# Second-layer PSUM placement, waits on the shared row bank, and when the diagonal blocks of the next tile are filled

A Trainium2 kernel in raw Bass, reviewed for correctness before it was run.

## The reference

~~~python
import numpy as np
import jax
import jax.numpy as jnp
def _softmax(x, axis=-1):
    return jax.nn.softmax(x, axis=axis)
def _gelu(x):
    return jax.nn.gelu(x, approximate=True)
def _silu(x):
    return jax.nn.silu(x)
def _sigmoid(x):
    return jax.nn.sigmoid(x)
def _layernorm(x, axis=-1, eps=1e-05):
    m = jnp.mean(x, axis=axis, keepdims=True)
    v = jnp.var(x, axis=axis, keepdims=True)
    return (x - m) / jnp.sqrt(v + eps)
def _scatter_add(tgt, idx, src, axis=0):
    return tgt.at[idx].add(src)
def _segment_sum(src, seg, n):
    return jax.ops.segment_sum(src, seg, n)
kernel_name = 'mk_dlrm_tower_d1_rec_r8_d1bef4'
def setup_inputs(seed: int=0):
    np.random.seed(seed)
    _w = jnp.asarray
    def _rec_inputs():
        import jax
        import jax.numpy as jnp
        _tk = jax.random.key(seed)
        dense_ctx = jax.random.normal(jax.random.fold_in(_tk, 190), (2048, 16), jnp.float32)
        ids = jnp.stack([jax.random.randint(jax.random.fold_in(_tk, 200 + f), (2048,), 0, v, jnp.int32) for f, v in enumerate([1250, 1250, 125000, 125000, 1000, 1250, 1250, 1000, 1250, 1000, 1250, 12500, 1250, 12500, 1250, 125000, 1250, 1250, 1250, 1000, 125000, 12500, 125000, 12500, 1000, 1250])], axis=1)
        tbl_0 = 0.05 * jax.random.normal(jax.random.fold_in(_tk, 500 + 0), (1250, 32), jnp.float32)
        tbl_1 = 0.05 * jax.random.normal(jax.random.fold_in(_tk, 500 + 1), (1250, 32), jnp.float32)
        tbl_2 = 0.05 * jax.random.normal(jax.random.fold_in(_tk, 500 + 2), (125000, 32), jnp.float32)
        tbl_3 = 0.05 * jax.random.normal(jax.random.fold_in(_tk, 500 + 3), (125000, 32), jnp.float32)
        tbl_4 = 0.05 * jax.random.normal(jax.random.fold_in(_tk, 500 + 4), (1000, 32), jnp.float32)
        tbl_5 = 0.05 * jax.random.normal(jax.random.fold_in(_tk, 500 + 5), (1250, 32), jnp.float32)
        tbl_6 = 0.05 * jax.random.normal(jax.random.fold_in(_tk, 500 + 6), (1250, 32), jnp.float32)
        tbl_7 = 0.05 * jax.random.normal(jax.random.fold_in(_tk, 500 + 7), (1000, 32), jnp.float32)
        tbl_8 = 0.05 * jax.random.normal(jax.random.fold_in(_tk, 500 + 8), (1250, 32), jnp.float32)
        tbl_9 = 0.05 * jax.random.normal(jax.random.fold_in(_tk, 500 + 9), (1000, 32), jnp.float32)
        tbl_10 = 0.05 * jax.random.normal(jax.random.fold_in(_tk, 500 + 10), (1250, 32), jnp.float32)
        tbl_11 = 0.05 * jax.random.normal(jax.random.fold_in(_tk, 500 + 11), (12500, 32), jnp.float32)
        tbl_12 = 0.05 * jax.random.normal(jax.random.fold_in(_tk, 500 + 12), (1250, 32), jnp.float32)
        tbl_13 = 0.05 * jax.random.normal(jax.random.fold_in(_tk, 500 + 13), (12500, 32), jnp.float32)
        tbl_14 = 0.05 * jax.random.normal(jax.random.fold_in(_tk, 500 + 14), (1250, 32), jnp.float32)
        tbl_15 = 0.05 * jax.random.normal(jax.random.fold_in(_tk, 500 + 15), (125000, 32), jnp.float32)
        tbl_16 = 0.05 * jax.random.normal(jax.random.fold_in(_tk, 500 + 16), (1250, 32), jnp.float32)
        tbl_17 = 0.05 * jax.random.normal(jax.random.fold_in(_tk, 500 + 17), (1250, 32), jnp.float32)
        tbl_18 = 0.05 * jax.random.normal(jax.random.fold_in(_tk, 500 + 18), (1250, 32), jnp.float32)
        tbl_19 = 0.05 * jax.random.normal(jax.random.fold_in(_tk, 500 + 19), (1000, 32), jnp.float32)
        tbl_20 = 0.05 * jax.random.normal(jax.random.fold_in(_tk, 500 + 20), (125000, 32), jnp.float32)
        tbl_21 = 0.05 * jax.random.normal(jax.random.fold_in(_tk, 500 + 21), (12500, 32), jnp.float32)
        tbl_22 = 0.05 * jax.random.normal(jax.random.fold_in(_tk, 500 + 22), (125000, 32), jnp.float32)
        tbl_23 = 0.05 * jax.random.normal(jax.random.fold_in(_tk, 500 + 23), (12500, 32), jnp.float32)
        tbl_24 = 0.05 * jax.random.normal(jax.random.fold_in(_tk, 500 + 24), (1000, 32), jnp.float32)
        tbl_25 = 0.05 * jax.random.normal(jax.random.fold_in(_tk, 500 + 25), (1250, 32), jnp.float32)
        _rk = jax.random.fold_in(_tk, 7)
        W_top1 = 0.0606339 * jax.random.normal(jax.random.fold_in(_tk, 801), (272, 512), jnp.float32)
        W_top2 = 0.0441942 * jax.random.normal(jax.random.fold_in(_tk, 802), (512, 256), jnp.float32)
        W_top3 = 0.0625 * jax.random.normal(jax.random.fold_in(_tk, 803), (256, 1), jnp.float32)
        b_top1 = jnp.zeros((512,), jnp.float32)
        b_top2 = jnp.zeros((256,), jnp.float32)
        return (dense_ctx, ids, tbl_0, tbl_1, tbl_2, tbl_3, tbl_4, tbl_5, tbl_6, tbl_7, tbl_8, tbl_9, tbl_10, tbl_11, tbl_12, tbl_13, tbl_14, tbl_15, tbl_16, tbl_17, tbl_18, tbl_19, tbl_20, tbl_21, tbl_22, tbl_23, tbl_24, tbl_25, W_top1, b_top1, W_top2, b_top2, W_top3)
    dense_ctx, ids, tbl_0, tbl_1, tbl_2, tbl_3, tbl_4, tbl_5, tbl_6, tbl_7, tbl_8, tbl_9, tbl_10, tbl_11, tbl_12, tbl_13, tbl_14, tbl_15, tbl_16, tbl_17, tbl_18, tbl_19, tbl_20, tbl_21, tbl_22, tbl_23, tbl_24, tbl_25, W_top1, b_top1, W_top2, b_top2, W_top3 = _rec_inputs()
    def _L0_rec_setup():
        import jax, jax.numpy as jnp
        import numpy as np
        M_FIELDS = 26
        H1 = 128
        H2 = 128
        BATCH = 256
        EMB_K = 32
        def _cin_layer(x_prev, x0, W, b):
            return jnp.einsum('bik,bjk,hij->bhk', x_prev, x0, W) + b[None, :, None]
        key = jax.random.key(seed)
        k0, k1, k2, k3, k4 = jax.random.split(key, 5)
        inputs = jax.random.normal(k0, (BATCH, M_FIELDS, EMB_K), dtype=jnp.float32)
        W1 = jax.random.normal(k1, (H1, M_FIELDS, M_FIELDS), dtype=jnp.float32) * 0.05
        b1 = jax.random.normal(k2, (H1,), dtype=jnp.float32) * 0.05
        W2 = jax.random.normal(k3, (H2, H1, M_FIELDS), dtype=jnp.float32) * 0.05
        b2 = jax.random.normal(k4, (H2,), dtype=jnp.float32) * 0.05
        return {'inputs': inputs, 'W1': W1, 'b1': b1, 'W2': W2, 'b2': b2}
    _L0_rec_all = _L0_rec_setup()
    _L0_rec_in = {k: v for k, v in _L0_rec_all.items() if k in ('W1', 'b1', 'W2', 'b2')}
    del _L0_rec_all
    return {'dense_ctx': dense_ctx, 'ids': ids, 'tbl_0': tbl_0, 'tbl_1': tbl_1, 'tbl_2': tbl_2, 'tbl_3': tbl_3, 'tbl_4': tbl_4, 'tbl_5': tbl_5, 'tbl_6': tbl_6, 'tbl_7': tbl_7, 'tbl_8': tbl_8, 'tbl_9': tbl_9, 'tbl_10': tbl_10, 'tbl_11': tbl_11, 'tbl_12': tbl_12, 'tbl_13': tbl_13, 'tbl_14': tbl_14, 'tbl_15': tbl_15, 'tbl_16': tbl_16, 'tbl_17': tbl_17, 'tbl_18': tbl_18, 'tbl_19': tbl_19, 'tbl_20': tbl_20, 'tbl_21': tbl_21, 'tbl_22': tbl_22, 'tbl_23': tbl_23, 'tbl_24': tbl_24, 'tbl_25': tbl_25, 'W_top1': W_top1, 'b_top1': b_top1, 'W_top2': W_top2, 'b_top2': b_top2, 'W_top3': W_top3, 'L0_rec_W1': _L0_rec_in['W1'], 'L0_rec_b1': _L0_rec_in['b1'], 'L0_rec_W2': _L0_rec_in['W2'], 'L0_rec_b2': _L0_rec_in['b2']}
def reference(dense_ctx, ids, tbl_0, tbl_1, tbl_2, tbl_3, tbl_4, tbl_5, tbl_6, tbl_7, tbl_8, tbl_9, tbl_10, tbl_11, tbl_12, tbl_13, tbl_14, tbl_15, tbl_16, tbl_17, tbl_18, tbl_19, tbl_20, tbl_21, tbl_22, tbl_23, tbl_24, tbl_25, W_top1, b_top1, W_top2, b_top2, W_top3, L0_rec_W1, L0_rec_b1, L0_rec_W2, L0_rec_b2):
    import jax
    import jax.numpy as jnp
    def _L0_rec_ref(inputs, W1, b1, W2, b2):
        import jax, jax.numpy as jnp
        import numpy as np
        M_FIELDS = 26
        H1 = 128
        H2 = 128
        BATCH = 256
        EMB_K = 32
        def _cin_layer(x_prev, x0, W, b):
            return jnp.einsum('bik,bjk,hij->bhk', x_prev, x0, W) + b[None, :, None]
        x1 = _cin_layer(inputs, inputs, W1, b1)
        x2 = _cin_layer(x1, inputs, W2, b2)
        res = jnp.concatenate([x1, x2], axis=1)
        return jnp.sum(res, axis=-1)
    e = jnp.stack([tbl_0[ids[:, 0]], tbl_1[ids[:, 1]], tbl_2[ids[:, 2]], tbl_3[ids[:, 3]], tbl_4[ids[:, 4]], tbl_5[ids[:, 5]], tbl_6[ids[:, 6]], tbl_7[ids[:, 7]], tbl_8[ids[:, 8]], tbl_9[ids[:, 9]], tbl_10[ids[:, 10]], tbl_11[ids[:, 11]], tbl_12[ids[:, 12]], tbl_13[ids[:, 13]], tbl_14[ids[:, 14]], tbl_15[ids[:, 15]], tbl_16[ids[:, 16]], tbl_17[ids[:, 17]], tbl_18[ids[:, 18]], tbl_19[ids[:, 19]], tbl_20[ids[:, 20]], tbl_21[ids[:, 21]], tbl_22[ids[:, 22]], tbl_23[ids[:, 23]], tbl_24[ids[:, 24]], tbl_25[ids[:, 25]]], axis=1)
    z = _L0_rec_ref(e, L0_rec_W1, L0_rec_b1, L0_rec_W2, L0_rec_b2)
    z = z.reshape(z.shape[0], -1)
    h = jnp.concatenate([z, dense_ctx], axis=1)
    h = jnp.maximum(h @ W_top1 + b_top1, 0.0)
    h = jnp.maximum(h @ W_top2 + b_top2, 0.0)
    y = h @ W_top3
    return y
_drawn_inputs = setup_inputs
def setup_inputs(seed=0):
    import zlib
    import numpy as np
    out = dict(_drawn_inputs(seed))
    spreads = {'b_top1': (0.0, 2.0), 'b_top2': (0.0, 0.8)}
    factors = {'tbl_0': 8.0,
     'tbl_1': 8.0,
     'tbl_2': 8.0,
     'tbl_3': 8.0,
     'tbl_4': 8.0,
     'tbl_5': 8.0,
     'tbl_6': 8.0,
     'tbl_7': 8.0,
     'tbl_8': 8.0,
     'tbl_9': 8.0,
     'tbl_10': 8.0,
     'tbl_11': 8.0,
     'tbl_12': 8.0,
     'tbl_13': 8.0,
     'tbl_14': 8.0,
     'tbl_15': 8.0,
     'tbl_16': 8.0,
     'tbl_17': 8.0,
     'tbl_18': 8.0,
     'tbl_19': 8.0,
     'tbl_20': 8.0,
     'tbl_21': 7.662,
     'tbl_22': 8.0,
     'tbl_23': 8.0,
     'tbl_24': 8.0,
     'tbl_25': 8.0,
     'L0_rec_W1': 8.0,
     'L0_rec_W2': 4.091,
     'dense_ctx': 5.559}
    for name, (base, spread) in spreads.items():
        noise = np.random.default_rng([zlib.crc32(name.encode()), seed]).standard_normal(out[name].shape)
        drawn = base * np.exp(spread * noise) if base else spread * noise
        out[name] = jnp.asarray(drawn.astype(out[name].dtype))
    for name, factor in factors.items():
        out[name] = (out[name] * factor).astype(out[name].dtype)
    return out
~~~

## The kernel before

This version deadlocked:

~~~text
DeadlockException: Deadlock detected!
simulate(): machine quiescent with 24 timeline(s) still parked — deadlock:
  core 0 I-1539: parked on SemWait { wait: SyncWait { sync_type: semaphore, id: 116, ant_name: Some("rows_full"), wait_mode: sem_ge_imm, wait_value: Some(4), wait_reg: None }, receive_overhead_ns: 7 }
  core 0 I-1540: parked on DeviceAcquire { device: Engine { engine: DVE, component: WAIT_STAGE }, role: OTHER, parts: DeviceParts { mask: 65535, mode: 0 } }
  core 0 I-1541: parked on DeviceAcquire { device: Engine { engine: DVE, component: WAIT_STAGE }, role: OTHER, parts: DeviceParts { mask: 65535, mode: 0 } }
  core 0 I-1543: parked on DeviceAcquire { device: Engine { engine: DVE, component: WAIT_STAGE }, role: OTHER, parts: DeviceParts { mask: 65535, mode: 0 } }
  core 0 I-2392: parked on SemWait { wait: SyncWait { sync_type: semaphore, id: 131, ant_name: Some("embT_ready"), wait_mode: sem_ge_imm, wait_value: Some(4), wait_reg: None }, receive_overhead_ns: 4 }
  core 0 I-303: parked on SemWait { wait: SyncWait { sync_type: semaphore, id: 136, ant_name: Some("t_full"), wait_mode: sem_ge_imm, wait_value: Some(14), wait_reg: None }, receive_overhead_ns: 8 }
  core 0 I-3428: parked on DeviceAcquire { device: Engine { engine: PE, component: WAIT_STAGE }, role: OTHER, parts: DeviceParts { mask: 65535, mode: 0 } }
[cut]
~~~

Parts that the change does not touch are left out, as marked.

~~~python
from contextlib import ExitStack
import concourse.bass as bass
from concourse import mybir
fp32 = mybir.dt.float32
int32 = mybir.dt.int32
bf16 = mybir.dt.bfloat16
fp32r = mybir.dt.float32r
ALU = mybir.AluOpType
ACT = mybir.ActivationFunctionType
NP = 128
B, F, K = 2048, 26, 32
H = 128
ND = 16
N1, N2 = 512, 256
TILES = B // NP
Q = NP // K
GROUPS = NP // Q
HALF = GROUPS // 2
UNIT = 2
UNITS = GROUPS // UNIT
BANK = 512
HF = F // 2
def tri(r):
    return r * (r + 1) // 2
NPAIR = tri(HF)
CONST = NPAIR
FIELD0 = 96
ROWS = FIELD0 + HF
ONE = F
TS = F + 1
LOW = 64
UPPER = CONST + 1 - LOW
SMALL = 7
TALL = 10
P28, N28 = 0, HF - 1
NU_LAST, MU_SMALL, MU_TALL = 0, 1, 1 + SMALL
P1, N1S = P28 + N28, 4
CROSS = [(0, 4), (4, 7), (7, 10), (10, 13)]
ONE_UPPER = [(1, 3), (2, 3)]
NPACK = P1 + N1S
KP = 96 + UPPER
V_ONE, V_P1 = 0, 1
V_OTHER = V_P1 + N1S
V_OWN = V_OTHER + HF
V_P28 = V_OWN + HF - SMALL
NV = V_P28 + N28
PARTS = 3
SHORTS = 10
PER_BANK = 5
PACED = 11
def short_fields(rows):
    return sorted(range(F), key=lambda f: rows[f])[:SHORTS]
def build(nc, dense_ctx, ids, short_ids, tables, W_top1, b_top1, W_top2, b_top2, W_top3, W1, b1, W2, b2, out):
    ctx = ExitStack()
    with ctx:
        def sb(name, shape, dt=fp32):
            return ctx.enter_context(nc.sbuf_tensor(name, shape, dt))
        def sem(name):
            return ctx.enter_context(nc.semaphore(name))
        SHORT = short_fields([table.shape[0] for table in tables])
        short_rows_of = [tables[f].shape[0] for f in SHORT]
        SIZES = sorted(set(short_rows_of))
        CHUNK = max(n for n in range(1, NP + 1) if all(size % n == 0 for size in SIZES))
        CHUNKS = [size // CHUNK for size in SIZES]
        OF_SIZE = [[o for o in range(SHORTS) if short_rows_of[o] == size] for size in SIZES]
        FIRST_CHUNK = [sum(rows // CHUNK for rows in short_rows_of[:o]) for o in range(SHORTS + 1)]
        ALL_CHUNKS = FIRST_CHUNK[SHORTS]
        assert all(short_rows_of[o] <= short_rows_of[o + 1] for o in range(SHORTS - 1))
        BY_CHUNK = [min(o for o in range(SHORTS) if short_rows_of[o] > c * CHUNK) for c in range(CHUNKS[-1])]
        ONEHOT_AT = [sum(SHORTS - BY_CHUNK[d] for d in range(c)) for c in range(CHUNKS[-1] + 1)]
        BY_FIELD = sorted(SHORT)
        ROW_PARTS = [BY_FIELD[j:j + PER_BANK] for j in range(0, SHORTS, PER_BANK)]
        idx = sb("idx", [NP, TILES * F], int32)
        emb = [sb(f"emb{n}", [NP, F * K]) for n in range(2)]
        embT = [sb(f"embT{n}", [NP, GROUPS, F]) for n in range(2)]
        diag = sb("diag", [NP, GROUPS, Q, F + 1])
        PAIRS_SIZE, PACK_SIZE = 2 * HALF * 2 * ROWS, NPACK * NP
        work = sb("work", [NP, PAIRS_SIZE + PACK_SIZE])
        pairs = work[:, 0:PAIRS_SIZE].rearrange("p (n g c x) -> p n g c x", n=2, g=HALF, c=2)
        packs = work[:, PAIRS_SIZE:PAIRS_SIZE + PACK_SIZE].rearrange("p (s b) -> p s b", s=NPACK)
        t_area = sb("t_area", [NP, 2 * 2 * TS * NP])
        tsum = t_area[:, :].rearrange("p (n s b) -> p n s b", n=2, s=2 * TS)
        v = sb("v", [NP, NV, H])
        ident = sb("ident", [NP, NP])
        top1_hi, top1_lo = (sb(f"top1_{part}", [NP, 2, N1], fp32r) for part in ("hi", "lo"))
        top1d = sb("top1d", [3 * K, N1 + N2], fp32r)
        top2_hi, top2_lo = (sb(f"top2_{part}", [NP, N1 // NP, N2], fp32r) for part in ("hi", "lo"))
        top3 = sb("top3", [NP, N2])
        b2k = sb("b2k", [NP, 1])
        denseT = sb("denseT", [3 * K, B], fp32r)
        z_hi, z_lo = (sb(f"z_{part}", [NP, 2, 2, NP], fp32r) for part in ("hi", "lo"))
        h1_hi, h1_lo = (sb(f"h1_{part}", [NP, N1], fp32r) for part in ("hi", "lo"))
        y = sb("y", [NP, TILES])
        zero = sb("zero", [NP, 1])
        table_parts = sb("table_parts", [CHUNK, ALL_CHUNKS, PARTS, K], bf16)
        ids_all = sb("ids_all", [CHUNK, SHORTS, NP], int32)
        ids_left = sb("ids_left", [CHUNK, SHORTS, NP], bf16)
        onehot_area = sb("onehot", [NP, ALL_CHUNKS * NP], bf16)
        onehot = onehot_area[0:CHUNK, :].rearrange("p (j b) -> p j b", b=NP)
        first_row_int, first_row = sb("first_row_int", [NP, len(SIZES)], int32), sb("first_row", [NP, len(SIZES)])
        moved = work[:, 0:F * F * HF].rearrange("p (c x y z) -> p c x y z", c=2, x=HF, y=F)
        assert F * F * HF <= PAIRS_SIZE + PACK_SIZE
        T_SIZE = 2 * TS * NP
        cut = [0, 0]
        def part_of_tsum(n, size):
            cut[n] += size
            assert cut[n] <= T_SIZE
            return t_area[:, n * T_SIZE + cut[n] - size:n * T_SIZE + cut[n]]
        w2raw = part_of_tsum(0, H * F).rearrange("p (i m) -> p i m", m=F)
        w1raw = part_of_tsum(0, F * F).rearrange("p (r c) -> p r c", c=F)
        w2T = part_of_tsum(1, F * H).rearrange("p (m h) -> p m h", h=H)
        w1p = part_of_tsum(1, 2 * (NPAIR + 1)).rearrange("p (c x) -> p c x", c=2)
        w1s = [part_of_tsum(1, F * HF).rearrange("p (y z) -> p y z", y=F) for c in range(2)]
        top1_raw = part_of_tsum(0, 2 * N1).rearrange("p (a n) -> p a n", a=2)
        onehot_words = onehot_area[:, :].bitcast(fp32)
        chunks_of = [len(of) * chunks for of, chunks in zip(OF_SIZE, CHUNKS)]
        raw_tables = [area[0:CHUNK, 0:n * K].rearrange("p (c k) -> p c k", k=K)
                      for area, n in zip((part_of_tsum(0, chunks_of[0] * K), onehot_words), chunks_of)]
        assert len(SIZES) == 2
        extra = [onehot_words[:, 0:F * NPAIR].rearrange("p (y x) -> p y x", y=F),
                 part_of_tsum(1, F * NPAIR).rearrange("p (y x) -> p y x", y=F)]
        dense_raw = part_of_tsum(1, TILES * ND).rearrange("p (t c) -> p t c", c=ND)
        dense, dense_hi, dense_lo = (v[:, s:s + TILES * K // H, :].rearrange("p s (t c) -> p (s t) c", c=K)
                                     for s in (0, 4, 8))
        top_raw = v[0:3 * K, 12:12 + (N1 + N2) // H, :].rearrange("p s h -> p (s h)")
        assert 12 + (N1 + N2) // H <= V_OWN
        top2_raw = packs[:, 0:8, :].rearrange("p (a s) b -> p a (s b)", a=N1 // NP)
        dense_hiT, dense_loT = (embT[n][:, :, :].rearrange("p g m -> p (g m)")[:, 0:TILES * K].rearrange("p (t c) -> p t c", c=K)
                                for n in range(2))
        psum = ctx.enter_context(nc.psum_tensor("psum", [NP, 8, BANK], fp32))
        T_BANKS = 3
        z_ps, h2_ps = (psum[:, 3, half * (BANK // 2):(half + 1) * (BANK // 2)] for half in range(2))
        h1_ps = psum[:, 4:6, :].rearrange("p c (a n b) -> p (c a) n b", n=2, b=NP)
        def rows_ps(t, part):
            return psum[:, part if isinstance(t, int) and t == 0 else 7 - part, 0:PER_BANK * PARTS * K]
        w1_in, w2_in, b1_in, b2_in = sem("w1_in"), sem("w2_in"), sem("b1_in"), sem("b2_in")
        dense_in, top_in = sem("dense_in"), sem("top_in")
        idx_in = sem("idx_in")
        gathered = [[sem(f"gathered{n}_{c}") for c in range(2)] for n in range(2)]
        short_in = sem("short_in")
        ids_in = sem("ids_in")
        rows_known = sem("rows_known")
        left_ready = sem("left_ready")
        onehot_ready = sem("onehot_ready")
        rows_full, rows_ready = sem("rows_full"), sem("rows_ready")
        ident_zero, ident_ready = sem("ident_zero"), sem("ident_ready")
        zero_ready, diag_zero = sem("zero_ready"), sem("diag_zero")
        v_zero = sem("v_zero")
        top_zero = sem("top_zero")
        dense_ready = sem("dense_ready")
        dve_own = sem("dve_own")
        sym_ready = sem("sym_ready")
        prep_full = sem("prep_full")
        prep_out = sem("prep_out")
        extra_ready = sem("extra_ready")
        consts_ready = sem("consts_ready")
        embT_ready, diag_ready = sem("embT_ready"), sem("diag_ready")
        pairs_ready = sem("pairs_ready")
        pieces_out, packs_ready = sem("pieces_out"), sem("packs_ready")
        t_full, t_out = sem("t_full"), sem("t_out")
        z_full, z_out = sem("z_full"), sem("z_out")
        h1_full, h1_out = sem("h1_full"), sem("h1_out")
        top1_in, top1_ready = sem("top1_in"), sem("top1_ready")
        top2_in, top2_ready = sem("top2_in"), sem("top2_ready")
        z_lo_ready, h1_lo_ready = sem("z_lo_ready"), sem("h1_lo_ready")
        h2_full, y_ready = sem("h2_full"), sem("y_ready")
        stored = sem("stored")
        def rows_in(i, n, c):
            return 16 * sum(f // HF == c for f in range(F) if f not in SHORT) * (i + 1)
        w2T_jobs = [range(m, min(m + 4, F)) for m in range(0, F, 4)]
        v_jobs = [([("one", c, 0, CONST + 1 - c) for c in range(2)],
                   [(c, 1, 0, LOW, LOW * c, V_ONE) for c in range(2)]
                   + [(c, 1, LOW, CONST + 1 - c, 32 * ONE_UPPER[c][0], V_P1 + ONE_UPPER[c][1]) for c in range(2)])]
        for j, (lo, hi) in enumerate(CROSS):
            v_jobs.append(([("cross", 0, nu, HF) for nu in range(lo, hi)], [(0, hi - lo, 0, HF, 32 * j, V_P1)]))
        JOBS_W1 = len(v_jobs)
        for c in range(2):
            for lo in range(0, HF, 4):
                hi = min(lo + 4, HF)
                at = (32 * 2 * c, V_P28 + lo) if lo < N28 else (32 * (2 * c + 1), V_P28 + NU_LAST)
                v_jobs.append(([("other", c, nu, CONST + 1) for nu in range(lo, hi)],
                               [(0, hi - lo, 0, LOW, LOW * c, V_OTHER + lo), (0, hi - lo, LOW, CONST + 1, *at)]))
            for lo in range(0, HF, 4):
                moves = []
                for mu in range(lo, min(lo + 4, HF)):
                    rows = tri(mu + 1)
                    if mu < SMALL:
                        moves.append((mu - lo, 1, 0, rows, 32 * (2 * c + 1), V_P28 + MU_SMALL + mu))
                        continue
                    moves.append((mu - lo, 1, 0, min(rows, LOW), LOW * c, V_OWN + mu - SMALL))
                    if mu >= TALL:
                        moves.append((mu - lo, 1, LOW, rows, 32 * (2 * c + 1), V_P28 + MU_TALL + mu - TALL))
                v_jobs.append(([("own", c, mu, tri(mu + 1)) for mu in range(lo, min(lo + 4, HF))], moves))
        AFTER_W2T = len(w2T_jobs)
        AFTER_MOVED = AFTER_W2T + F
        AFTER_V0 = AFTER_MOVED + (JOBS_W1 + len(v_jobs)) // 2
        PREPS = AFTER_MOVED + len(v_jobs)
        def prep_bank(n):
            return psum[:, 4 + n % 4, :]
        block = ctx.enter_context(nc.Block())
        @block.sync
        def _(eng):
# ... lines 203 to 230 left out
            for t in range(2, TILES):
                eng.wait_ge(left_ready, t)
                load_ids_all(t)
            eng.wait_ge(y_ready, TILES)
            eng.dma_start(out.rearrange("(p t) o -> p (t o)", p=NP), y[:, :]).then_inc(stored, 16)
            eng.wait_ge(stored, 16)
        LOADS_TOP = 10
        @block.gpsimd
        def _(eng):
# ... lines 240 to 245 left out
            def gather(t, paced_by, marks):
                n = t % 2
                fields = [f for f in range(F) if f not in SHORT]
                for j, f in enumerate(fields):
                    mark = marks(j)
                    if mark > 0 and (j == 0 or mark > marks(j - 1)):
                        eng.wait_ge(paced_by, mark)
                        eng.nop(nofuse=True)
# ... lines 254 to 261 left out
            for t in range(2, TILES):
                eng.wait_ge(embT_ready, 2 * (t - 1))
                gather(t, t_full, lambda j, done=UNITS * (t - 2): done + 1 + min(j, PACED) * UNITS // PACED if j < PACED else 0)
        @block.vector
        def _(eng):
# ... lines 267 to 289 left out
            for q in range(Q):
                part = slice(K * q, K * q + K)
                nc.vector.memset(diag[part, :, q, ONE], 1.0)
            def make_onehot(t):
                eng.wait_ge(ids_in, 16 * (t + 1))
# ... lines 295 to 304 left out
            def make_rows(t, n):
                for part, fields in enumerate(ROW_PARTS):
                    eng.wait_ge(rows_full, 2 * t + part + 1)
                    of_field = rows_ps(t, part).rearrange("p (j a k) -> p j k a", a=PARTS, k=K)
                    runs = [j for j, f in enumerate(fields) if j == 0 or fields[j - 1] != f - 1] + [PER_BANK]
                    for lo, hi in zip(runs, runs[1:]):
                        last = nc.vector.tensor_reduce(
                            emb[n][:, fields[lo] * K:(fields[lo] + hi - lo) * K].rearrange("p (j k) -> p j k", k=K),
                            of_field[:, lo:hi], mybir.AxisListType.X, ALU.add)
                last.then_inc(rows_ready, 1)
            def lay_out_dense(at, src):
                dst = denseT[at:at + K, :].rearrange("p (t q g) -> p q t g", q=Q, g=GROUPS)
# ... lines 317 to 322 left out
            for raw, of in zip(raw_tables, OF_SIZE):
                mine = slice(FIRST_CHUNK[of[0]], FIRST_CHUNK[of[-1] + 1])
                for part in range(PARTS):
                    nc.vector.tensor_copy(table_parts[:, mine, part, :], raw).then_inc(dve_own, 1)
                    own += 1
                    eng.wait_ge(dve_own, own)
                    if part + 1 < PARTS:
                        nc.vector.tensor_tensor(raw, raw, table_parts[:, mine, part, :], ALU.subtract).then_inc(dve_own, 1)
                        own += 1
                        eng.wait_ge(dve_own, own)
# ... lines 333 to 397 left out
            def pack(t, n):
                if not (isinstance(t, int) and t < 1):
                    eng.wait_ge(z_full, t)
                eng.wait_ge(t_out, UNITS * t + UNITS)
                for c in range(2):
                    first, second = 32 * 2 * c, 32 * (2 * c + 1)
# ... lines 404 to 425 left out
            def z_low(t, n):
                eng.wait_ge(z_out, t + 1)
                nc.vector.tensor_tensor(z_lo[:, 0, n, :], z_ps[:, 0:NP], z_hi[:, 0, n, :].bitcast(fp32), ALU.subtract)
                nc.vector.scalar_tensor_tensor(z_lo[:, 1, n, :], z_ps[:, NP:2 * NP], b2k[:, 0:1],
                                               z_hi[:, 1, n, :].bitcast(fp32), ALU.add, ALU.subtract)\
                    .then_inc(z_lo_ready, 1)
# ... lines 432 to 436 left out
            def make_y(t):
                eng.wait_ge(h2_full, t + 1)
                nc.vector.scalar_tensor_tensor(h2_ps[:, 0:N2], h2_ps[:, 0:N2], 0.0, top3[:, :], ALU.max, ALU.mult,
                                               accum_out=y[:, bass.ds(t, 1)]).then_inc(y_ready, 1)
            def tile(t, i, n):
                if not (isinstance(t, int) and t < 1):
                    make_rows(t, n)
                eng.wait_ge(rows_ready, t + 1)
                e = embT[n][:, :, :]
                halves = e.rearrange("p g (c r) -> p g c r", c=2)
                for c in range(2):
                    eng.wait_ge(gathered[n][c], rows_in(i, n, c))
                    if c == 0 and not (isinstance(t, int) and t < 2):
                        eng.wait_ge(diag_ready, 2 * t - 2)
                    nc.vector.transpose(e[:, :, c * HF:(c + 1) * HF].rearrange("p g m -> p m g"),
                                        emb[n][:, c * HF * K:(c + 1) * HF * K].rearrange("p (m k) -> p m k", k=K))\
                        .then_inc(embT_ready, 1)
                eng.wait_ge(embT_ready, 2 * t + 2)
                for half in range(2):
                    if not (isinstance(t, int) and t < 1):
                        eng.wait_ge(t_full, UNITS * t - UNITS + (UNITS // 2) * (half + 1))
                    g = slice(HALF * half, HALF * half + HALF)
                    nc.vector.tensor_copy(pairs[:, half, :, 0, FIELD0:ROWS], e[:, g, 0:HF])
                    for r in range(HF):
                        last = nc.vector.tensor_tensor(pairs[:, half, :, :, tri(r):tri(r) + r + 1], halves[:, g, :, 0:r + 1],
                                                       halves[:, g, :, r:r + 1].broadcast_to([NP, HALF, 2, r + 1]), ALU.mult)
                    last.then_inc(pairs_ready, 1)
                known = isinstance(t, int)
                if known and t == 0:
                    eng.wait_ge(prep_full, AFTER_V0)
                    make_onehot(1)
                    split_top2()
                    zero_packs()
                elif not known or t + 1 < TILES:
                    make_onehot(t + 1)
                if not known or t >= 2:
                    z_low(t - 2, n)
                if not known or t >= 4:
                    make_y(t - 4)
                if not known or t >= 1:
                    pack(t - 1, 1 - n)
                if not known or t >= 3:
                    h1_low(t - 3, 1 - n)
            for t in range(4):
# ... lines 481 to 497 left out
        def _(eng):
# ... lines 499 to 502 left out
                .then_inc(v_zero, 1)
            for n, ms in enumerate(w2T_jobs):
                eng.wait_ge(prep_full, n + 1)
                nc.scalar.copy(w2T[:, ms[0]:ms[-1] + 1, :].rearrange("p m h -> p (m h)"),
                               prep_bank(n)[:, 0:len(ms) * H]).then_inc(prep_out, 1)
            for x in range(F):
                n = AFTER_W2T + x
                eng.wait_ge(prep_full, n + 1)
                nc.scalar.copy(moved[:, x // HF, x % HF, x % HF:F, :].rearrange("p y z -> p (y z)"),
                               prep_bank(n)[:, 0:(F - x % HF) * HF]).then_inc(prep_out, 1)
            def v_out(lo, hi):
                for n in range(lo, hi):
                    eng.wait_ge(prep_full, n + 1)
                    for a, count, row, end, at, s in v_jobs[n - AFTER_MOVED][1]:
                        last = nc.scalar.copy(v[at:at + end - row, s:s + count, :],
                                              prep_bank(n)[row:end, a * H:(a + count) * H].rearrange("p (s h) -> p s h", h=H))
                    last.then_inc(prep_out, 1)
            def fill_diag(t, n, half, quadrants=range(Q)):
                eng.wait_ge(embT_ready, 2 * t + 2)
                if not (isinstance(t, int) and t < 1):
                    eng.wait_ge(t_full, UNITS * t - UNITS + (UNITS // 2) * (half + 1))
                g = slice(HALF * half, HALF * half + HALF)
                for q in quadrants:
                    part = slice(K * q, K * q + K)
                    last = nc.scalar.copy(diag[part, g, q, 0:F],
                                          embT[n][part, g, :])
                if Q - 1 in quadrants:
                    last.then_inc(diag_ready, 1)
            def unit_out(t, n, u):
                if u == 0 and isinstance(t, int) and t == 0:
                    eng.wait_ge(top1_ready, 1)
                if u == 0 and not (isinstance(t, int) and t < 2):
                    eng.wait_ge(z_full, t - 1)
                    eng.wait_ge(packs_ready, t - 1)
                eng.wait_ge(t_full, UNITS * t + u + 1)
                src = psum[0:ROWS, u % T_BANKS, :].rearrange("p (b c) -> p b c", b=UNIT)
                src = src[:, :, 0:Q * 2 * TS].rearrange("p g (q s) -> p g q s", q=Q)
                dst = tsum[0:ROWS, n].rearrange("p s (q g) -> p g q s", q=Q)[:, UNIT * u:UNIT * u + UNIT]
                nc.scalar.copy(dst, src).then_inc(t_out, 1)
            def z_move(t, i, n):
                if not (isinstance(i, int) and i < 1):
                    eng.wait_ge(h1_full, i)
                eng.wait_ge(z_full, t + 1)
                nc.scalar.copy(z_hi[:, 0, n, :], z_ps[:, 0:NP])
                nc.scalar.activation(z_hi[:, 1, n, :], z_ps[:, NP:2 * NP], ACT.Identity, bias=b2k[:, 0:1]).then_inc(z_out, 1)
            def h1_move(t, i, n):
                if not (isinstance(t, int) and t < 1):
                    eng.wait_ge(h2_full, t)
                eng.wait_ge(h1_full, i + 1)
                nc.scalar.activation(h1_hi[:, :].rearrange("p (a b) -> p a b", b=NP), h1_ps[:, :, n, :],
                                     ACT.Relu).then_inc(h1_out, 1)
            def step(t, i, n):
                known = isinstance(t, int)
                if not known or t < TILES:
                    for u in range(UNITS // 2):
                        unit_out(t, n, u)
                if not known or 3 <= t < TILES:
                    h1_move(t - 3, i - 2 + n, 1 - n)
                if not known or t < TILES:
                    for u in range(UNITS // 2, UNITS):
                        unit_out(t, n, u)
                        q = u - UNITS // 2
                        if known and t == 0 and q < Q:
                            fill_diag(1, 1, 0, [q])
                if not known or 1 <= t < TILES - 1:
                    fill_diag(t + 1, 1 - n, 0)
                if not known or t < TILES - 1:
                    fill_diag(t + 1, 1 - n, 1)
                if known and t == TILES - 1:
                    h1_move(t - 2, i - 1, 1)
                if not known or t >= 1:
                    z_move(t - 1, i - 1 + n, 1 - n)
            eng.wait_ge(consts_ready, 1)
            eng.wait_ge(v_zero, 1)
            v_out(AFTER_MOVED, AFTER_V0)
            for half in range(2):
                fill_diag(0, 0, half)
            v_out(AFTER_V0, PREPS)
            for t in range(6):
                step(t, t // 2, t % 2)
            with eng.Fori(3, TILES // 2 - 1) as i:
                for n in range(2):
                    step(2 * i + n, i, n)
            for t in range(TILES - 2, TILES + 1):
                step(t, t // 2, t % 2)
            for n in range(2):
                h1_move(TILES - 2 + n, TILES // 2 - 1, n)
        @block.tensor
        def _(eng):
            def free_bank(n):
                if n >= 4:
                    eng.wait_ge(prep_out, n - 3)
            eng.wait_ge(ident_ready, 1)
            eng.wait_ge(w2_in, 16)
            for n, ms in enumerate(w2T_jobs):
                free_bank(n)
                for a, m in enumerate(ms):
                    last = nc.tensor.transpose(prep_bank(n)[:, a * H:(a + 1) * H], w2raw[:, :, m], ident[:, :])
                last.then_inc(prep_full, 1)
            eng.wait_ge(sym_ready, 1)
            for x in range(F):
                n = AFTER_W2T + x
                eng.wait_ge(prep_out, max(n - 3, x // 4 + 1))
                nc.tensor.matmul(prep_bank(n)[:, 0:(F - x % HF) * HF], w2T[:, x, :],
                                 w1s[x // HF][:, x % HF:F, :].rearrange("p y z -> p (y z)"),
                                 start=True, stop=True).then_inc(prep_full, 1)
            def make_v():
                eng.wait_ge(b1_in, 32)
                for n, (columns, _) in enumerate(v_jobs, AFTER_MOVED):
                    free_bank(n)
                    if n == AFTER_MOVED + JOBS_W1:
                        eng.wait_ge(extra_ready, 1)
                    if n == AFTER_V0:
                        eng.wait_ge(extra_ready, 2)
                    for a, (what, c, third, rows) in enumerate(columns):
                        dst = prep_bank(n)[0:rows, a * H:(a + 1) * H]
                        if what == "one":
                            last = nc.tensor.matmul(dst, w1p[:, c, 0:rows], ident[:, :], start=True, stop=True)
                        elif what == "cross":
                            last = nc.tensor.matmul(dst, w1s[c][:, HF + third, 0:rows], ident[:, :], start=True, stop=True)
                        else:
                            y_local = third + HF * (what == "other")
                            m = HF * c + third if what == "own" else HF * (1 - c) + third
                            nc.tensor.matmul(dst, w1p[:, c, 0:rows], w2T[:, m, :], start=True, stop=False)
                            pr = min(rows, NPAIR)
                            last = nc.tensor.matmul(prep_bank(n)[0:pr, a * H:(a + 1) * H], extra[c][:, y_local, 0:pr],
                                                    ident[:, :], start=False, stop=True)
                    last.then_inc(prep_full, 1)
            def t_units(t, n, half):
                eng.wait_ge(pairs_ready, 2 * t + half + 1)
                eng.wait_ge(diag_ready, 2 * t + half + 1)
                for u in range(half * UNITS // 2, (half + 1) * UNITS // 2):
                    if not isinstance(t, int) or t + 1 < TILES:
                        for part, at in enumerate((9, 13) if isinstance(t, int) and t == 0 else (3, 9)):
                            if u == at:
                                short_rows(t + 1, part)
                    before = u - T_BANKS if u >= T_BANKS else max(w for w in range(UNITS) if w % T_BANKS == u) - UNITS
                    if not (isinstance(t, int) and UNITS * t + before < 0):
                        eng.wait_ge(t_out, UNITS * t + before + 1)
                    for j in range(UNIT):
                        g = UNIT * u + j
                        at = j * (BANK // UNIT)
                        dst = psum[0:ROWS, u % T_BANKS, at:at + Q * 2 * TS]
                        dst = dst.rearrange("p (q s) -> p q s", q=Q)
                        for c in range(2):
                            last = nc.tensor.matmul(dst[:, :, c * TS:(c + 1) * TS], pairs[:, half, g % HALF, c, :],
                                                    diag[:, g, :, :], start=True, stop=True)
                    last.then_inc(t_full, 1)
            def cin(t, n):
                moments, packed = tsum[:, n], packs
                eng.wait_ge(packs_ready, t + 1)
                if isinstance(t, int) and t == 0:
                    eng.wait_ge(prep_out, PREPS)
                else:
                    eng.wait_ge(z_lo_ready, t)
                terms = [(V_ONE, moments, ONE, 2 * LOW)] + [(V_P1 + a, packed, P1 + a, KP) for a in range(N1S)]
                for a, (s, src, slot, rows) in enumerate(terms):
                    nc.tensor.matmul(z_ps[:, 0:NP], v[0:rows, s, :], src[0:rows, slot, :],
                                     start=(a == 0), stop=(a == len(terms) - 1))
                terms = [(V_OTHER + nu, moments, HF + nu, 2 * LOW) for nu in range(HF)]
                terms += [(V_OWN + mu - SMALL, moments, mu, 2 * LOW) for mu in range(SMALL, HF)]
                terms += [(V_P28 + a, packed, P28 + a, KP) for a in range(N28)]
                for a, (s, src, slot, rows) in enumerate(terms):
                    last = nc.tensor.matmul(z_ps[:, NP:2 * NP], v[0:rows, s, :], src[0:rows, slot, :],
                                            start=(a == 0), stop=(a == len(terms) - 1))
                last.then_inc(z_full, 1)
            def short_rows(t, part):
                eng.wait_ge(onehot_ready, t + 1)
                if isinstance(t, int) and t == 1:
                    eng.wait_ge(prep_out, PREPS)
                elif not (isinstance(t, int) and t == 0):
                    eng.wait_ge(rows_ready, t)
                for j, f in enumerate(ROW_PARTS[part]):
                    o = SHORT.index(f)
                    chunks = short_rows_of[o] // CHUNK
                    for c in range(chunks):
                        last = nc.tensor.matmul(rows_ps(t, part)[:, j * PARTS * K:(j + 1) * PARTS * K],
                                                onehot[:, ONEHOT_AT[c] + o - BY_CHUNK[c], :],
                                                table_parts[:, FIRST_CHUNK[o] + c].rearrange("p a k -> p (a k)"),
                                                start=(c == 0), stop=(c == chunks - 1))
                last.then_inc(rows_full, 1)
            def layer1(i):
                if isinstance(i, int) and i == 0:
                    eng.wait_ge(dense_ready, 3)
                    eng.wait_ge(top1_ready, 1)
                else:
                    eng.wait_ge(h1_lo_ready, 2 * i)
                eng.wait_ge(z_out, 2 * i + 2)
                for a in range(N1 // NP):
                    dst = h1_ps[:, a, :, :].rearrange("p n b -> p (n b)")
                    cols = slice(a * NP, (a + 1) * NP)
                    nc.tensor.matmul(dst, top1d[:, cols], denseT[:, bass.ts(i, 2 * NP)], start=True, stop=False)
                    for top1, z in ((top1_hi, z_hi), (top1_lo, z_hi), (top1_hi, z_lo)):
                        if a == 0 and z is z_lo:
                            eng.wait_ge(z_lo_ready, 2 * i + 2)
                        for s in range(2):
                            last = nc.tensor.matmul(dst, top1[:, s, cols], z[:, s, :, :].rearrange("p n b -> p (n b)"),
                                                    start=False, stop=(z is z_lo and s == 1))
                last.then_inc(h1_full, 1)
            def layer2(t, n):
                eng.wait_ge(h1_out, t + 1)
                if isinstance(t, int) and t == 0:
                    eng.wait_ge(top2_ready, 1)
                else:
                    eng.wait_ge(y_ready, t)
                dst = h2_ps[:, 0:N2]
                nc.tensor.matmul(dst, denseT[:, 0:NP], top1d[:, N1:N1 + N2], start=True, stop=False)
                for h1, top2 in ((h1_hi, top2_hi), (h1_hi, top2_lo), (h1_lo, top2_hi)):
                    if h1 is h1_lo:
                        eng.wait_ge(h1_lo_ready, t + 1)
                    for s in range(N1 // NP):
                        last = nc.tensor.matmul(dst, h1[:, s * NP:(s + 1) * NP], top2[:, s, :], start=False,
                                                stop=(h1 is h1_lo and s == N1 // NP - 1))
                last.then_inc(h2_full, 1)
            def step(t, i, n):
                known = isinstance(t, int)
                if not known or t < TILES:
                    t_units(t, n, 0)
                if n == 1 and (not known or t >= 3):
                    layer1(i - 1)
                if not known or t < TILES:
                    t_units(t, n, 1)
                if not known or 3 <= t < TILES:
                    layer2(t - 3, 1 - n)
                if not known or t >= 1:
                    cin(t - 1, 1 - n)
                if known and t == TILES - 1:
                    layer2(t - 2, 1)
            for part in range(2):
                short_rows(0, part)
            eng.wait_ge(consts_ready, 1)
            eng.wait_ge(top_in, 16 * LOADS_TOP)
            make_v()
            for t in range(4):
                step(t, t // 2, t % 2)
            with eng.Fori(2, TILES // 2 - 1) as i:
                for n in range(2):
                    step(2 * i + n, i, n)
            for t in range(TILES - 2, TILES + 1):
                step(t, t // 2, t % 2)
            layer1(TILES // 2 - 1)
            for n in range(2):
                layer2(TILES - 2 + n, n)
def kernel(**inputs):
    import numpy as np
    import concourse.bacc as bacc
    from concourse.bass_utils import run_bass_kernel_spmd
    nc = bacc.Bacc("TRN2", target_bir_lowering=False, num_devices=1, dynamic_dma_scratch_size=4096)
    arrays = {}
    def dram(name):
        a = np.ascontiguousarray(inputs[name])
        arrays[f"in_{name}"] = a
        return nc.dram_tensor(f"in_{name}", a.shape, mybir.dt.from_np(a.dtype), kind="ExternalInput").ap()
    out = nc.dram_tensor("out_y", (B, 1), fp32, kind="ExternalOutput").ap()
    rows = [inputs[f"tbl_{f}"].shape[0] for f in range(F)]
    by_tile = np.asarray(inputs["ids"])[:, short_fields(rows)].reshape(NP, TILES, SHORTS)
    inputs["short_ids"] = by_tile.transpose(2, 1, 0).reshape(SHORTS, B)
    build(nc, dram("dense_ctx"), dram("ids"), dram("short_ids"), [dram(f"tbl_{f}") for f in range(F)],
          dram("W_top1"), dram("b_top1"), dram("W_top2"), dram("b_top2"), dram("W_top3"),
          dram("L0_rec_W1"), dram("L0_rec_b1"), dram("L0_rec_W2"), dram("L0_rec_b2"), out)
    r = run_bass_kernel_spmd(nc, [arrays], core_ids=[0])
    return r.results[0]["out_y"]
~~~

## The change

The version moves the second-layer accumulator out of the bank that holds the CIN sums, into bank 6, which also receives the second part of the one-hot table rows. Two waits on the tensor engine make the two users of bank 6 take turns. ScalarE now evacuates all sixteen units of a tile before it fills the diagonal blocks of the next one, in the same form for every tile. The interleaved fill used for the first tile goes away.

~~~diff
--- before.py
+++ after.py
@@ -128,9 +128,9 @@
         dense_hiT, dense_loT = (embT[n][:, :, :].rearrange("p g m -> p (g m)")[:, 0:TILES * K].rearrange("p (t c) -> p t c", c=K)
                                 for n in range(2))
         psum = ctx.enter_context(nc.psum_tensor("psum", [NP, 8, BANK], fp32))
         T_BANKS = 3
-        z_ps, h2_ps = (psum[:, 3, half * (BANK // 2):(half + 1) * (BANK // 2)] for half in range(2))
+        z_ps, h2_ps = (psum[:, n, :] for n in (3, 6))
         h1_ps = psum[:, 4:6, :].rearrange("p c (a n b) -> p (c a) n b", n=2, b=NP)
         def rows_ps(t, part):
             return psum[:, part if isinstance(t, int) and t == 0 else 7 - part, 0:PER_BANK * PARTS * K]
         w1_in, w2_in, b1_in, b2_in = sem("w1_in"), sem("w2_in"), sem("b1_in"), sem("b2_in")
@@ -560,15 +560,11 @@
                     h1_move(t - 3, i - 2 + n, 1 - n)
                 if not known or t < TILES:
                     for u in range(UNITS // 2, UNITS):
                         unit_out(t, n, u)
-                        q = u - UNITS // 2
-                        if known and t == 0 and q < Q:
-                            fill_diag(1, 1, 0, [q])
-                if not known or 1 <= t < TILES - 1:
-                    fill_diag(t + 1, 1 - n, 0)
                 if not known or t < TILES - 1:
-                    fill_diag(t + 1, 1 - n, 1)
+                    for half in range(2):
+                        fill_diag(t + 1, 1 - n, half)
                 if known and t == TILES - 1:
                     h1_move(t - 2, i - 1, 1)
                 if not known or t >= 1:
                     z_move(t - 1, i - 1 + n, 1 - n)
@@ -671,8 +667,10 @@
                 if isinstance(t, int) and t == 1:
                     eng.wait_ge(prep_out, PREPS)
                 elif not (isinstance(t, int) and t == 0):
                     eng.wait_ge(rows_ready, t)
+                    if part == 1 and not (isinstance(t, int) and t < 5):
+                        eng.wait_ge(y_ready, t - 4)
                 for j, f in enumerate(ROW_PARTS[part]):
                     o = SHORT.index(f)
                     chunks = short_rows_of[o] // CHUNK
                     for c in range(chunks):
@@ -704,8 +702,10 @@
                 if isinstance(t, int) and t == 0:
                     eng.wait_ge(top2_ready, 1)
                 else:
                     eng.wait_ge(y_ready, t)
+                if not (isinstance(t, int) and t + 4 >= TILES):
+                    eng.wait_ge(rows_ready, t + 5)
                 dst = h2_ps[:, 0:N2]
                 nc.tensor.matmul(dst, denseT[:, 0:NP], top1d[:, N1:N1 + N2], start=True, stop=False)
                 for h1, top2 in ((h1_hi, top2_hi), (h1_hi, top2_lo), (h1_lo, top2_hi)):
                     if h1 is h1_lo:
~~~

## The check

The check is the build for the chip, then a run in the instruction-level simulator with its race detector on. The run must end, and the outputs must be finite and agree with the reference within bounds. The ways it can end:

A. it passes
B. a data race: two accesses to the same memory (SBUF, PSUM or DRAM) that nothing orders, a PSUM bank conflict among them
C. a semaphore race: a wait that different increments can meet, or an increment or clear that is not ordered with a wait and can change what the wait sees
D. deadlock or hang: instructions wait on each other for ever, whether the build finds the cycle, the simulator stops, or the run times out
E. NaN or inf turns up in an output or on the way
F. wrong values: finite, but they differ from the reference by more than the check allows
G. a read of memory that was never written or still holds another tile's data, or an access out of bounds
H. the build refuses the kernel: no space, an operand or instruction that the hardware rules do not allow, or a check of the builder such as low-precision accumulation
I. the chip stops the program with an error

## The review, before the run

**The old cycle.** In step 0, ScalarE ran `fill_diag(1, 1, 0, [q])` right after unit 8.
- That call waits for `embT_ready >= 4`, so it needs VectorE's `tile(1)`, whose `make_rows(1)` waits for `rows_full >= 4`.
- The fourth increment comes from `short_rows(1, 1)` at u == 13.
- With `t_out` stuck at 9, the tensor engine stops at u = 12, which needs 10.

Now units 8 to 15 all precede the fill, so u = 13 is reached and the cycle is gone. `diag_ready` still gets 2 before step 0 and 2 in each of steps 0 to 14, 32 in all. The last wait is 2·15+2 = 32.

**Bank 6, rows after h2.** Step t issues `short_rows(t+1, 1)` at u == 9.
- The previous user of the bank is `make_y(t-4)`, fed by `layer2(t-4)` in step t-1.
- The wait `eng.wait_ge(y_ready, t - 4)`, with argument t+1, asks for t-3, which is exactly that `make_y`.
- It is skipped for arguments below 5. Argument 4 runs in step 3, before `layer2(0)`, so the skip is right.
- The loop starts at step 4, argument 5, and waits for 1. Step 14 waits for 11.

**Bank 6, h2 after rows.** `layer2(t-3)` waits for `rows_ready >= t+2`, which means `make_rows(t+1)` has read the bank.
- The increment sits on the last reduce of part 1.
- `layer2(11)` waits for 16, and 16 increments exist.
- `layer2(12)` and later skip the wait. No rows are made in step 15, and `layer2(11)` already waited for the last read.
- `y_ready >= t` still protects one h2 from the next.

**Do the new waits close a cycle?** This is the place that deserves the least trust.
- In step t the tensor engine stops at `layer2(t-3)` until VectorE enters `tile(t+1)`, so `tile(t)` must finish without anything later from the tensor engine.
- `z_low(t-2)` and `pack(t-1)` need `cin(t-2)`, which ran in step t-1. `make_y(t-4)` needs `layer2(t-4)`, also in step t-1.
- `h1_low(t-3)` needs `h1_move(t-3)`, which ScalarE runs after unit 7. That needs `layer1`, which precedes the second half of step t or ran in step t-1, and `h2_full >= t-3`.
- `make_rows(t+1)` comes before the `gathered` waits, and its input was issued at u == 9, ahead of `layer2`.
- The new `y_ready` wait at u == 9 needs `z_out >= t-1`, from the end of ScalarE's step t-1. No cycle.

**Start and end.** In step 3, `layer2(0)` waits for `rows_ready >= 5`. `tile(3)` ends with `h1_low(0)`, which needs `layer1(0)`, issued earlier in step 3. In step 15, `layer2(13)` needs `make_y(12)`. That tail code is hidden but unchanged.

**Other banks.**
- Bank 3 now holds only z. `cin` waits for `z_lo_ready`, and `z_low` waits for `z_out`, so both readers finish first.
- Banks 4 and 5 are guarded by `h1_lo_ready` and `h1_full`.
- Bank 7 is guarded by `rows_ready >= t`.
- The preparation's use of banks 6 and 7 ends with `prep_out >= PREPS`, awaited at t == 1.
- The Trainium skill's PSUM page asks for ordering per bank and quadrant, not per address. These waits order whole banks.

**Accumulation bits.** Each group in bank 6 opens with `start=True` and closes before the next opens on the same engine, so the bank-wide clear harms no open sum.

**diag, embT and shapes.** `fill_diag(t+1)` waits for `t_full` of tile t. VectorE waits for `diag_ready >= 2t-2` before it reuses `embT`. `z_ps` and `h2_ps` are now 512 columns wide, and every use slices 256 or fewer.

**Semaphores.** VectorE alone increments `y_ready` and `rows_ready`, in program order. The register forms stay positive over the loop, where i runs from 2 to 6.

**Numerics.** The arithmetic does not change. What remains is hidden code that the deadlocked run never reached.

A 0.82, B 0.05, C 0.02, D 0.05, E 0.01, F 0.02, G 0.01, H 0.02, I 0.00

Forecast: A

## The result

The version passed the check. It also gave the right result on a Trainium2 chip.

## Why

The earlier run and this pass settle the deadlock. The rest is argued from the printed lines; no run with a single wait removed is shown.

**The cycle that is gone.** In the old step 0, the tensor engine at u = 12 waits for `t_out >= 10`.
- The tenth increment is ScalarE's `unit_out` of unit 9. In ScalarE's order it comes after `fill_diag(1, 1, 0, [q])` with q = 0, which waits for `embT_ready >= 4`.
- Those increments are VectorE's transposes in `tile(1)`, which follow `make_rows(1)` and its wait for `rows_full >= 4`.
- The fourth `rows_full` comes from `short_rows(1, 1)` at u == 13, after u = 12 in the tensor engine's order.

The printed tool text shows the parked waits for `rows_full` 4 and `embT_ready` 4; the one for `t_out` is not in the printed part. The gather's wait for `t_full` 14 also fits a count of 12.

After the change, all sixteen `unit_out` calls precede the fill, so u = 13 is reached. For step 1 and later the old code already filled both halves after unit 15. The ScalarE edit therefore alters step 0 only.

**Bank 6, rows after h2.** At u == 9 of step t (t of 4 or more) the tensor engine writes rows over h2 of tile t-4. `eng.wait_ge(y_ready, t - 4)`, called with t+1, asks for t-3, whose last increment is `make_y(t-4)`.
- That call is in VectorE's `tile(t)`, and its input `layer2(t-4)` was issued in step t-1.
- The other waits on the way to u == 9 do not cover it. `make_rows(t)` and `make_onehot(t+1)` both come before `make_y(t-4)` in `tile(t)`.
- Asking for one more would need `make_y(t-3)`. Its `layer2(t-3)` lies later in the same step, so that would deadlock (not run).
- The skip tests `isinstance(t, int)`, so it acts on the unrolled steps alone. Step 4 is the first trip of the loop, where `t` is a register value, so its wait stays whatever constant the skip names.

**Bank 6, h2 after rows.** `eng.wait_ge(rows_ready, t + 5)` in `layer2(t-3)` asks for t+2, the increment at the end of `make_rows(t+1)`.
- Its rows were issued earlier in step t. VectorE can finish `tile(t)` with what steps up to t-1 gave it, plus `layer1` and the units of step t.
- One less would let `layer2` overwrite rows still waiting to be read. One more would need rows from step t+1, a deadlock, and 17 in `layer2(11)`, where only 16 exist (neither run).
- The skip from `layer2(12)` on is right. `layer2(11)` has already waited for 16, and step 15 makes no rows.

**Loop forms.** i runs from 2 to 6, so t runs from 4 to 13. The register waits become `y_ready` 1 to 10 and `rows_ready` 6 to 15. Step 14, unrolled, asks for 11 and 16.

**Bank 3.** It now holds only z. `z_low` waits for `z_out`, and the next `cin` waits for `z_lo_ready`.

**Not settled.** The old run stopped before any `layer2`, so that run does not show whether h2 in bank 3 was unsafe or only slower. The VectorE tail and `h1_low` are left out; the pass covers them, but the printed code does not.

## On a chip

The check's race detector counts PSUM bank conflicts as races, but how real collisions and leftover written-bits behave is a matter for the chip; the Trainium skill's PSUM page says collisions raise an error or give wrong data, and that the bits persist from earlier kernels. Here whole-bank waits and `start=True` on the first matmul of each group address both in the printed code, and the chip run gave the right result.

## The review in hindsight

The forecast was right. The deciding step was "Do the new waits close a cycle?". It placed each call in its engine's order: `make_rows(t+1)` reads rows issued at u == 9, ahead of `layer2`, and `make_y(t-4)` needs only `layer2(t-4)` from step t-1. The old cycle was also read correctly from the counts, with `t_out` at 9 and u = 12 needing 10.

Two places are thin. "Banks 4 and 5 are guarded by `h1_lo_ready` and `h1_full`" names semaphores without the chain. `h1_move` waits for `h2_full`, and `layer2` needs `h1_lo_ready` first, so the earlier `h1_low` has finished. The review also did not say that the ScalarE edit changes step 0 alone, which would have shortened the search.

## What to carry to other kernels

When two users are moved into one PSUM bank, write a wait in each direction and evaluate it at the first trip, in the loop, and at the last trip, the skips included. Then check that each awaited increment comes from work issued before the waiter in the waiter's own engine order, following every engine in between. When one engine's work is interleaved with another task's wait, as in the old step 0, count how many banks the producer can still fill before it needs the work behind that wait.
